# A change to a kernel

A Trainium2 kernel in raw Bass for eight cores. Each change is traced through the code before it is run; then its result is given, and at the end why.

## The inputs

From the reference program:

~~~python
kernel_name = 'mk_sandwich_d1_jaxref_1024_a1d1f6'
def setup_inputs(seed: int = 0):
    np.random.seed(seed)
    _w = jnp.asarray
    def _L0_attn_setup():
        import math
        import jax, jax.numpy as jnp
        import numpy as np
        B, T, E, H, L = (2, 2048, 1024, 16, 1024)
        key = jax.random.key(seed)
        ks = jax.random.split(key, 11)
        w = lambda k, shape: jax.random.normal(k, shape, jnp.float32) * 0.02
        return {'x': jax.random.normal(ks[0], (B, T, E), jnp.float32), 'Wq': w(ks[1], (E, E)), 'bq': jnp.zeros((E,), jnp.float32), 'Wk': w(ks[2], (E, E)), 'bk': jnp.zeros((E,), jnp.float32), 'Wv': w(ks[3], (E, E)), 'bv': jnp.zeros((E,), jnp.float32), 'Wl': w(ks[4], (E, L)), 'bl': jnp.zeros((L,), jnp.float32), 'Wo': w(ks[5], (L, E)), 'bo': jnp.zeros((E,), jnp.float32)}
    _L0_attn_in = _L0_attn_setup()
    def _L0_ffn_setup():
        import jax, jax.numpy as jnp
        import numpy as np
        B, S, D = (8, 4096, 1024)
        E, R, K = (6, 16, 2)
        key = jax.random.key(seed)
        ks = jax.random.split(key, 9)
        sc = 0.02
        return {'x': jax.random.normal(ks[0], (B, S, D), jnp.float32), 'base_W': jax.random.normal(ks[1], (D, D), jnp.float32) * sc, 'base_b': jax.random.normal(ks[2], (D,), jnp.float32) * sc, 'shared_A': jax.random.normal(ks[3], (R, D), jnp.float32) * sc, 'shared_B': jax.random.normal(ks[4], (D, R), jnp.float32) * sc, 'routed_A': jax.random.normal(ks[5], (E, R, D), jnp.float32) * sc, 'routed_B': jax.random.normal(ks[6], (E, D, R), jnp.float32) * sc, 'router_W': jax.random.normal(ks[7], (E, D), jnp.float32) * sc, 'router_b': jax.random.normal(ks[8], (E,), jnp.float32) * sc}
    _L0_ffn_in = _L0_ffn_setup()
    _d = {
        "L0_attn_x": _L0_attn_in["x"],
        "L0_attn_Wq": _L0_attn_in["Wq"],
        "L0_attn_bq": _L0_attn_in["bq"],
        "L0_attn_Wk": _L0_attn_in["Wk"],
        "L0_attn_bk": _L0_attn_in["bk"],
        "L0_attn_Wv": _L0_attn_in["Wv"],
        "L0_attn_bv": _L0_attn_in["bv"],
        "L0_attn_Wl": _L0_attn_in["Wl"],
        "L0_attn_bl": _L0_attn_in["bl"],
        "L0_attn_Wo": _L0_attn_in["Wo"],
        "L0_attn_bo": _L0_attn_in["bo"],
        "L0_ffn_base_W": _L0_ffn_in["base_W"],
        "L0_ffn_base_b": _L0_ffn_in["base_b"],
        "L0_ffn_shared_A": _L0_ffn_in["shared_A"],
        "L0_ffn_shared_B": _L0_ffn_in["shared_B"],
        "L0_ffn_routed_A": _L0_ffn_in["routed_A"],
        "L0_ffn_routed_B": _L0_ffn_in["routed_B"],
        "L0_ffn_router_W": _L0_ffn_in["router_W"],
        "L0_ffn_router_b": _L0_ffn_in["router_b"],
    }
    _x0 = _d["L0_attn_x"]
    _d["L0_attn_x"] = jax.random.normal(jax.random.fold_in(jax.random.key(seed), 1), (16, 2048, 1024), dtype=_x0.dtype)
    del _x0
    return _d
~~~

## The kernel

This version passes the check below. Parts that the changes do not touch are left out, as marked.

~~~python
import numpy as np
import ml_dtypes
from contextlib import ExitStack
import concourse.bass as bass
import concourse.mybir as mybir
from concourse.bass_utils import run_bass_kernel_spmd
F32 = mybir.dt.float32
BF16 = mybir.dt.bfloat16
U32 = mybir.dt.uint32
AF = mybir.ActivationFunctionType
ALU = mybir.AluOpType
NSEQ = 2
T = 2048
D = 1024
NCH = 8
SLT = 512
EPS = 1e-5
SHIFT = 3.0
# ... lines 19 to 47 stand in the diff
        self.xn, self.xfree, self.xslot = 0, [None] * 6, {}
# ... lines 49 to 55 stand in the diff
        self.k_store, self.v_store, self.k_direct, self.v_direct = {}, {}, {}, {}
        self.u_done = {}
# ... lines 58 to 74 stand in the diff
        self.evn += 1
        return "V" if self.evn % 2 else "S"
    def later(self, dm, st):
        if self.tail:
# ... lines 79 to 86 left out
    def take_x(self, key, last):
        slot = self.xn % (6 if self.front else 3)
# ... lines 89 to 95 left out
    def emit(self, st):
        kind = st[0]
# ... lines 98 to 106 stand in the diff
            self.take_x(st[1:], ("xn", st[1:]))
        elif kind == "ln":
# ... lines 109 to 133 left out
    def group_end(self, key):
        kind = key[0]
        if kind in ("ti", "fv", "v0") or kind == "k" and key[1] == 0:
# ... lines 137 to 148 left out
        elif kind == "v1":
            _, sl, tt, jh = key
            nd = len([j for j in range(jh * 4, jh * 4 + 4) if j in self.whole_pairs])
# ... lines 152 to 176 left out
        elif kind == "y" and key[2] == 1:
            n = key[1]
            self.rstd("y", n)
# ... lines 180 to 186 stand in the diff
    def parts(self, *key):
        cost = {"h": 8 * NA / 512.0}.get(key[0], 1.0)
        return [(cost, key + (i,), None) for i in range(PARTS[key[0]])]
    def run(self, pieces):
        for _, st, _ in pieces:
            self.emit(st)
    def add(self, st, cost=0.0, ready=None):
        self.filler.append((cost, st, ready))
# ... lines 195 to 198 left out
    def within(group, item, at=4):
# ... lines 200 to 239 left out
        for sl in range(3):
# ... lines 241 to 245 left out
        for sl in range(4):
            self.run(self.parts("v0", sl, 0))
        self.front = False
        self.front_fills = list(self.fills)
    def head_pair(self, j):
        out = []
        for sl in range(4):
# ... lines 253 to 266 left out
        for sl in range(4):
# ... lines 268 to 284 left out
        filler = self.filler
        self.need = {}
# ... lines 287 to 295 left out
        self.need[1] = len(filler)
# ... lines 297 to 305 left out
        self.n_in = len(filler)
        self.total0 = cost0()
# ... lines 308 to 312 left out
    def build_second_half(self):
        filler, add, parts, past, held = self.filler, self.add, self.parts, self.past, self.held
# ... lines 315 to 338 left out
        for n in range(NT - 2):
            tu = [(2.0, ("tu", n + 1, 0), past(("l", n + 1), 2))] if n + 1 < NT - 2 else []
# ... lines 341 to 386 left out
        gates(c, 1)
        y0, y1 = held(parts("y", c, 0), lambda: self.tail), parts("y", c, 1)
# ... lines 389 to 414 stand in the diff
                if n_all - len(filler) > n_in:
                    queued += cost
            self.steps.append(("qk", 2 * m))
            self.steps.append(("qk", 2 * m + 1))
            rate = rate_of(m)
            credit = min(credit + rate, 1.6 * rate)
            while filler and credit > 0 and (filler[0][2] is None or filler[0][2]()):
                cost, st, _ = filler.pop(0)
                self.emit(st)
                credit -= cost
# ... lines 425 to 442 stand in the diff
                self.whole_pairs.add(j)
                self.steps.append(("kv", j, tuple(self.k_store.get(j, [])), tuple(self.v_store.get(j, []))))
        elif j == 7 and half is not None:
            self.mark["ul", NT - 2 + half] = self.m
        elif j == 7:
            self.steps.append(("usb", 8 + tq))
            self.u_done[8 + tq] = [self.m]
            if tq % 2 == 1 and tq // 2 + 2 < 4:
                self.later(2, ("ldq", tq // 2 + 2))
    def build_last(self):
        self.tail = True
        self.ring, self.rn = list(range(8)), 0
        filler, emit, parts = self.filler, self.emit, self.parts
# ... lines 456 to 484 left out
def build_nc():
# ... lines 486 to 500 left out
    P = Plan()
    with ExitStack() as ctx:
        base = (nc.sbuf_base + 31) // 32 * 32
        ctx.enter_context(nc.sbuf_tensor("slab", [128, 212480], mybir.dt.uint8))
        def place(name, off, shape, dt):
            return nc.alloc_sbuf_tensor_at(name, [128] + shape, dt, offset=base + off)
# ... lines 507 to 509 left out
        k_sb = place("k_sb", 49152, [NCH, T], BF16)
        wkT_sb = place("wkT_sb", 65536, [NCH, D], BF16)
        v_sb = place("v_sb", 81920, [NCH, VJ], BF16)
        wvT_sb = place("wvT_sb", 98560, [NCH, D], BF16)
        X0 = 115200
        xfm = [place("xfm%d" % i, X0 + 8192 * i, [NCH, SLT], BF16) for i in range(4)]
# ... lines 516 to 529 stand in the diff
        astk = place("astk_sb", X0 + 24576, [NCH, NA], BF16)
        bstk = place("bstk_sb", X0 + 26464, [D], BF16)
        urow = [place("urow%d" % i, X0 + 28544 + 2048 * i, [D], BF16) for i in range(2)]
        wo_sb = place("wo_sb", 0, [NCH, D], BF16)
# ... lines 534 to 541 left out
        tail = {"off": 207488}
# ... lines 543 to 558 left out
        hs = [place("hs%d" % i, bv_off + 480 * i, [120], F32) for i in range(2)]
        hm = [place("hm%d" % i, bv_off + 960 + 256 * i, [128], BF16) for i in range(2)]
        hT = [place("hT%d" % i, bv_off + 1472 + 256 * i, [128], BF16) for i in range(2)]
        lg = [sm("lg%d" % i, [8], F32) for i in range(2)]
# ... lines 563 to 575 stand in the diff
            return ps(key).bitcast(BF16)
        def new(name):
            return ctx.enter_context(nc.semaphore(name))
        full = [new("full%d" % i) for i in range(8)]
        empt = [new("empty%d" % i) for i in range(8)]
        def filled(key):
            b, n = P.at[key]
            return full[b], n
# ... lines 584 to 590 stand in the diff
        rstd = new("rstd")
        zapp, zsum, yapp, ysum = (new(n) for n in ("zapp", "zsum", "yapp", "ysum"))
        zapp_l, zsum_l, yapp_l, ysum_l = (new(n) for n in ("zapp_l", "zsum_l", "yapp_l", "ysum_l"))
        ones_ok, bvlb_ok, gate_v, gate_e, hm_ok = (new(n) for n in ("ones_ok", "bvlb_ok", "gate_v", "gate_e", "hm_ok"))
        q_const, q_bkv, q_wvTa, q_wvTb, q_wq0, q_wq1, q_wo, q_bw, q_lora, q_rows = (
# ... lines 596 to 607 stand in the diff
        FRONT_END = ("fb", "v", 1)
        X0_LAST = ("v0", 3, 7)
# ... lines 610 to 613 left out
        def wsrc(name, lo=0, hi=D):
# ... lines 615 to 622 left out
        block = ctx.enter_context(nc.Block())
        @block.tensor
        def _(t):
            def wait_bank(key):
# ... lines 627 to 634 stand in the diff
                    r.then_inc(full[P.at[key][0]], 1)
            def transposes(key, src):
                pb = psb(key)
# ... lines 638 to 707 stand in the diff
                        t.wait_ge(q_row[h * NCH + k], 16 * ROW2[h])
                        for i in range(NCH):
                            if k == 0 and h == 1:
                                t.wait_ge(empt[i], 1)
                            r = t.matmul(bank(i), wkT_sb[:, k, i * 128:(i + 1) * 128],
                                         wl_sb[:, k, h * 512:(h + 1) * 512], start=(k == 0), stop=(k == NCH - 1))
                            if k == NCH - 1:
                                r.then_inc(full[i], 1)
                elif kind == "fb":
# ... lines 717 to 726 left out
                    r.then_inc(full[P.at[key][0]], 1)
# ... lines 728 to 763 left out
                elif kind == "v0":
                    _, sl, j, i = step
                    if i == 0:
                        if sl == 0 and j == 0:
                            for ii in range(NCH):
                                t.wait_ge(*emptied(("fv", ii, 1)))
# ... lines 770 to 774 left out
                    if i == 7:
                        r.then_inc(full[P.at[key][0]], 1)
                elif kind == "v1":
                    _, sl, tt, jh, k = step
# ... lines 779 to 788 left out
                        wait_bank(key)
                    one(key, k, NCH, 512, bvlb[:, k, :], wo_sb[:, k, h * 512:(h + 1) * 512])
# ... lines 791 to 797 stand in the diff
                        transposes_of = urow[n % 2][:]
                    wait_bank(key)
                    transposes(key, transposes_of)
                elif kind == "z":
                    _, n, h, k = step
                    if k == 0:
                        if h == 0:
                            t.wait_ge(*emptied(("tu", n)))
# ... lines 806 to 815 left out
                elif kind == "h":
                    n = step[1]
                    t.wait_ge(*emptied(("t3", n)))
# ... lines 819 to 843 left out
        def _(v):
# ... lines 845 to 850 left out
            def leave(key, out, in_):
                v.wait_ge(*filled(key))
                v.tensor_copy(out, in_).then_inc(empt[P.at[key][0]], 1)
            def biased(key, out, col, scale):
                v.wait_ge(*filled(key))
                v.tensor_scalar(out, ps(key), col, scale, ALU.add, ALU.mult).then_inc(empt[P.at[key][0]], 1)
# ... lines 857 to 862 left out
            v.wait_ge(q_const, 48)
            for step in P.steps:
# ... lines 865 to 885 stand in the diff
                        if half is not None:
                            o = o[:, half:half + 1, :]
                        if u == 64:
                            v.wait_ge(*filled(X0_LAST))
                        if n4 >= 10 and j == 0:
# ... lines 891 to 897 stand in the diff
                        if P.ev["fk", h, i] == "V":
                            leave(("fk", h, i), wkl_sb[:, i, h * 512:(h + 1) * 512], bank(i))
                elif kind == "fb":
                    _, n, h, _ = step
                    o = (0 if n == "k" else 8) + 4 * h
                    v.wait_ge(*filled(key))
                    v.tensor_tensor(bklc[:, o:o + 4], ps(key)[:, 0:4], bcols[:, 24 + 4 * h:28 + 4 * h],
                                    ALU.add).then_inc(empt[P.at[key][0]], 1)
# ... lines 906 to 908 left out
                elif kind == "ln":
                    _, seq, tt = step
                    slot, count, _ = P.xslot[seq, tt]
# ... lines 912 to 915 left out
                    v.wait_ge(q_x[slot], 16 * count)
                    stats("a", n, 0, xst[slot][:, 0:512])
                    stats("a", n, 1, xst[slot][:, 512:1024])
                elif kind == "ti" and P.ev[key] == "V":
                    _, seq, tt, _ = step
                    if seq == 1 and tt % 4 == 0:
                        v.wait_ge(*filled(FRONT_END if tt < 8 else ("v1", tt // 4 - 2, 3, 1)))
                    leave(key, xfm[xfm_of(seq, tt // 4)][:, :, (tt % 4) * 128:(tt % 4 + 1) * 128],
                          psb(key).rearrange("p (c t) -> p c t", c=NCH))
                elif kind == "k" and last and step[1] == 0 and P.ev[key] == "V":
                    _, _, sl, mo, _ = step
                    if sl == 0 and mo == 0:
                        v.wait_ge(*emptied(("fb", "k", 1)))
                    biased(key, k_sb[:, mo, sl * SLT:(sl + 1) * SLT], bklc[:, mo:mo + 1], 1.0)
                elif kind == "k" and last and step[1] == 1:
                    _, _, sl, mo, _ = step
                    if key in P.kqslot:
                        s, count = P.kqslot[key]
                        if count > 1:
# ... lines 935 to 948 stand in the diff
                    s, count = P.kqslot[key]
                    if count > 1:
                        v.wait_ge(q_kq[s], 16 * (count - 1))
                    else:
                        v.wait_ge(*filled(P.xn_free[2 + s // 2]))
# ... lines 954 to 961 left out
                elif kind == "v1" and last:
                    _, sl, tt, jh, _ = step
                    tok = sl * 4 + tt
                    nd = P.direct[key]
# ... lines 966 to 972 stand in the diff
                        s, count = P.voslot[key]
                        if count > 1:
# ... lines 975 to 979 left out
                    r.then_inc(empt[P.at[key][0]], 1)
                elif kind == "fold_end":
                    for h in range(2):
                        v.wait_ge(*emptied(("fb", "v", h)))
# ... lines 984 to 1016 left out
                elif kind == "zadd":
                    i = step[1]
                    slot, count, _ = P.xslot["u", NT - 1]
# ... lines 1020 to 1083 left out
                elif kind == "y" and last:
# ... lines 1085 to 1089 left out
                    v.tensor_tensor(o, ps(key), bb_t[:, h * 512:(h + 1) * 512],
                                    ALU.add).then_inc(empt[P.at[key][0]], 1)
                    v.wait_ge(*emptied(key))
                    stats("y", n, h, o)
                elif kind == "yadd":
# ... lines 1095 to 1097 left out
                    v.tensor_tensor(o, o, x2[(NT - 1) % 4][:, i * 512:(i + 1) * 512], ALU.add).then_inc(ysum_l, 1)
        @block.scalar
        def _(a):
            def leave(key, out, in_):
                a.wait_ge(*filled(key))
                a.activation(out, in_, AF.Copy).then_inc(empt[P.at[key][0]], 1)
            def halves(kind, n, buf, done):
                for i in range(2):
                    o = buf[:, i * 512:(i + 1) * 512]
                    a.wait_ge(rstd, 3 * P.rs_no[kind, n])
                    a.activation(o, o, AF.Identity, bias=rs[kind][n % 4][:, 2:3],
                                 scale=rs[kind][n % 4][:, 1:2]).then_inc(done, 1)
            for step in P.steps:
# ... lines 1111 to 1119 stand in the diff
                        if P.ev["fk", h, i] == "S":
                            leave(("fk", h, i), wkl_sb[:, i, h * 512:(h + 1) * 512], bank(i))
                elif kind == "fv" and last and P.ev[key] == "S":
                    _, i, h, _ = step
                    leave(key, wvl_sb[:, i, h * 512:(h + 1) * 512], ps(key))
                elif kind == "ln" and step[1] == 0:
                    _, seq, tt = step
                    n, slot = P.ln_no[seq, tt], P.xslot[seq, tt][0]
                    if P.xn_wait[seq, tt]:
                        a.wait_ge(*filled(P.xn_wait[seq, tt]))
                    a.wait_ge(rstd, 3 * P.rs_no["a", n])
                    a.activation(xn[P.xn_slot[seq, tt]][:], xst[slot][:], AF.Identity, bias=rs["a"][n % 4][:, 2:3],
                                 scale=rs["a"][n % 4][:, 1:2]).then_inc(xn0_ok, 1)
# ... lines 1133 to 1136 left out
                elif kind == "k" and last and step[1] == 0 and P.ev[key] == "S":
                    _, _, sl, mo, _ = step
                    a.wait_ge(*emptied(("fb", "k", mo // 4)))
                    a.wait_ge(*filled(key))
                    a.activation(k_sb[:, mo, sl * SLT:(sl + 1) * SLT], ps(key), AF.Identity, bias=bklc[:, mo:mo + 1],
                                 scale=1.0).then_inc(empt[P.at[key][0]], 1)
# ... lines 1143 to 1149 left out
                elif kind == "ln3" and step[1] == NT - 1:
# ... lines 1151 to 1153 left out
                    a.activation(xn3[n % 2][:], x2[n % 4][:], AF.Identity, bias=rs["x"][n % 4][:, 2:3],
                                 scale=rs["x"][n % 4][:, 1:2]).then_inc(xn3_last, 1)
# ... lines 1156 to 1163 left out
        def _(g):
# ... lines 1165 to 1193 left out
            for step in P.steps:
                kind, key = step[0], step[:-1]
                last = kind in PARTS and step[-1] == PARTS[kind] - 1
                if kind == "ln":
                    _, seq, tt = step
                    n, slot = P.ln_no[seq, tt], P.xslot[seq, tt][0]
# ... lines 1200 to 1215 left out
                elif kind == "z" and last and step[2] == 1:
                    n = step[1]
                    slot, count, _ = P.xslot["u", n]
# ... lines 1219 to 1236 left out
                elif kind == "ysum":
                    n = step[1]
                    g.wait_ge(yapp, n + 1)
                    if n == NT - 2:
                        g.wait_ge(hm_ok, NT)
                    g.tensor_tensor(y_sb[n % 2][:], y_sb[n % 2][:], x2[n % 4][:], ALU.add).then_inc(ysum, 1)
        @block.sync
        def _(y):
# ... lines 1245 to 1248 left out
            def load_x(key, seq, tt):
                slot, _, old = P.xslot[key]
                if old is not None and old[0] == "xn":
                    y.wait_ge(*xn_done(*old[1]))
                elif old is not None:
                    y.wait_ge(zsum, old[1] + 1)
                y.dma_start(out=xst[slot][:], in_=dx[seq, tt * 128:(tt + 1) * 128, :]).then_inc(q_x[slot], 16)
            def load_q(sl):
# ... lines 1257 to 1264 stand in the diff
            for step in P.steps:
                kind, key = step[0], step[:-1]
# ... lines 1267 to 1269 left out
                elif kind == "q" and last and step[1] == 1:
                    _, _, sl, mo, _ = step
                    s = P.kqslot[key][0]
                    y.wait_ge(*emptied(key))
                    y.dma_start(out=q_scr[sl, :, mo, :], in_=kq[s][:]).then_inc(q_kq[s], 16)
                elif kind == "k" and last and key in P.kqslot:
                    _, _, sl, mo, _ = step
                    s = P.kqslot[key][0]
                    y.wait_ge(*emptied(key))
                    y.dma_start(out=k_scr[mo, :, sl * SLT:(sl + 1) * SLT], in_=kq[s][:]).then_inc(q_kq[s], 16)
                elif kind == "v1" and last and key in P.voslot:
                    _, sl, tt, jh, _ = step
                    nd, s = P.direct[key], P.voslot[key][0]
                    y.wait_ge(*emptied(key))
                    y.dma_start(out=v_scr[jh * 4 + nd:jh * 4 + 4, :, sl * 4 + tt, :].rearrange("j p c -> p j c"),
                                in_=vout[s][:, nd:4, :]).then_inc(q_vo[s], 16)
                elif kind == "rows":
                    y.wait_ge(*filled(("v1", 2, 3, 1)))
                    for i, dst in enumerate((bo_t, bb_t)):
# ... lines 1289 to 1295 stand in the diff
                        sl = kk[2]
                        y.dma_start(out=k_sb[:, j, sl * SLT:(sl + 1) * SLT],
                                    in_=k_scr[j, :, sl * SLT:(sl + 1) * SLT]).then_inc(q_kl[j], 16)
# ... lines 1299 to 1308 left out
                    load_q(1)
                elif kind == "ldq":
# ... lines 1311 to 1323 stand in the diff
                    n = step[1]
                    p = n // 2
                    if n == 0:
                        y.wait_ge(*filled(IN1_LAST))
# ... lines 1328 to 1334 stand in the diff
                    y.dma_start(out=urow[n % 2][:], in_=u_scr[seq, tt]).then_inc(q_ur[n % 2], 16)
                elif kind == "tu":
# ... lines 1337 to 1342 left out
                elif kind == "yadd":
# ... lines 1344 to 1346 left out
                    y.dma_start(out=dout[seq, tt * 128:(tt + 1) * 128, i * 512:(i + 1) * 512],
                                in_=y_sb[(NT - 1) % 2][:, i * 512:(i + 1) * 512]).then_inc(q_y[(NT - 1) % 2], 16)
            y.wait_ge(q_y[0], 16 * (NT // 2))
            y.wait_ge(q_y[1], 16 * (NT // 2 + 1))
# ... lines 1351 to 1393 left out
~~~

## The check

Each version is built for the chip and then run in the instruction-level simulator with its race detector on. The run must end, and the outputs must be finite and agree with the reference within bounds. A version can fail by a data race, a semaphore race, a deadlock, NaN or inf, wrong values, a read of memory that it has not written, or a refusal by the build. The simulator fills memory that was never written with NaN and refuses most reads of bytes that still belong to an earlier tile. The race detector takes semaphore waits and drains, with what follows from them, as order. Queue order serves between TensorE's matmuls and transposes, except in the row-tile case below; on another engine it does not order a compute instruction's write after an earlier compute instruction's read, whatever the distance. It also counts as data races, when nothing orders them, two engines on one PSUM bank and 32-partition quadrant, reads included; two matmuls from different row tiles of one tiling mode into one bank and quadrant; and two Pool instructions in which different Q7 cores both read or both write the same 16 partitions, the cores being counted from each operand's start partition. A wait on an engine's compute instruction covers its earlier compute instructions. Most reads of SBUF or PSUM bytes last written under another tensor's name are refused, padding included.

## Change 1, to the kernel above

~~~diff
--- before.py
+++ after.py
@@ -19,29 +19,38 @@
 VJ = 16 * 130
 NA = 118
 NT = NSEQ * 16
-NSTEP = NSEQ * 8 * 8 * 8
-NM = NSTEP // 2
 NU = 120
+NI = 16 * 128
+NR = (NI + 4) // 5
+NP = 2 * NR
 PARTS = {"q": 8, "k": 8, "v0": 8, "v1": 8, "fv": 8, "bo": 8, "z": 8, "y": 9, "h": 1,
          "fb": 1, "ti": 1, "tu": 1, "t3": 1, "th": 1}
-SMALL = ("h", "ti", "tu", "t3", "th")
-def where(g):
-    if g < 8 * NU:
-        u, s = divmod(g, 8)
+def where(i):
+    if i < 16 * NU:
+        u, s = divmod(i, 16)
         if u < 64:
-            return u, s, s == 7, 0, u % 8, u // 8, None
-        return u, s, s == 7, 1, (u - 64) // 8, u % 8, None
-    u, s = divmod(g - 8 * NU, 4)
-    return NU + u, s, s == 3, 1, 7, u % 8, u // 8
-def score_end(seq, tq, j):
-    return 8 * ((j * 8 + tq) if seq == 0 else (64 + tq * 8 + j)) + 8
+            return u, s, s == 15, 0, u % 8, u // 8, None
+        return u, s, s == 15, 1, (u - 64) // 8, u % 8, None
+    u, s = divmod(i - 16 * NU, 8)
+    return NU + u, s, s == 7, 1, 7, u % 8, u // 8
+def pack_of(i):
+    r, t = divmod(i, 5)
+    return (2 * r, t) if t < 2 else (2 * r + 1, t - 2)
+def items_of(p):
+    lo = 5 * (p // 2) + (2 if p % 2 else 0)
+    return range(lo, min(lo + (3 if p % 2 else 2), NI))
+PLACES = ((0, 512), (256, 768), (1024, 1280))
+def unit_of(seq, tq, j):
+    return j * 8 + tq if seq == 0 else 64 + tq * 8 + j
+def packs_of(u):
+    return pack_of(16 * u + 15)[0] + 1
 class Plan:
     def __init__(self):
         self.steps = []
         self.at, self.fills = {}, [0] * 8
         self.ring, self.rn = list(range(8)), 0
+        self.open, self.closed, self.closings = set(), {}, 0
         self.front, self.tail, self.evn = True, False, 0
-        self.tail_groups = set()
         self.ev = {}
         self.m = 0
         self.due, self.mark = {}, {}
@@ -49,7 +58,7 @@
         self.xcount = [0] * 6
         self.ln_no, self.xn_slot, self.xn_wait, self.xn_free = {}, {}, {}, [None] * 4
         self.rs_no, self.rs = {}, 0
-        self.kqn, self.kqslot, self.kqcount = 0, {}, [0] * 4
+        self.kqn, self.kqslot, self.kqcount = 0, {}, [0] * 3
         self.von, self.voslot, self.vocount = 0, {}, [0] * 4
         self.whole_pairs = set()
         self.direct = {}
@@ -58,17 +67,21 @@
         self.gate_at, self.gates = {}, 0
         self.filler = []
         self.build()
-    def next_bank(self, big):
-        if len(self.ring) == 2 and not big:
-            return self.ring[self.rn % 2]
+    def next_bank(self):
+        if len(self.ring) == 3:
+            return min((b for b in self.ring if b not in self.open), key=lambda b: self.closed.get(b, 0))
         b = self.ring[self.rn % len(self.ring)]
         self.rn += 1
         return b
     def take(self, key, b):
         self.fills[b] += 1
         self.at[key] = (b, self.fills[b])
-        if self.tail:
-            self.tail_groups.add(key)
+        self.open.add(b)
+    def close(self, key):
+        b = self.at[key][0]
+        self.open.discard(b)
+        self.closings += 1
+        self.closed[b] = self.closings
     def evict_engine(self):
         if not self.front:
             return "V"
@@ -98,9 +111,10 @@
         if kind in PARTS:
             key, part = st[:-1], st[-1]
             if part == 0:
-                self.take(key, self.next_bank(kind not in SMALL))
+                self.take(key, self.next_bank())
             self.steps.append(st)
             if part == PARTS[kind] - 1:
+                self.close(key)
                 self.group_end(key)
             return
         if kind == "px":
@@ -180,7 +194,7 @@
             if n < NT - 3:
                 self.emit(("ysum", n))
     def kq_slot(self, key):
-        s = self.kqn % 4
+        s = self.kqn % 3
         self.kqn += 1
         self.kqcount[s] += 1
         self.kqslot[key] = (s, self.kqcount[s])
@@ -389,26 +403,36 @@
         filler += y0[:8] + y1[:8] + th_of(c) + y0[8:] + y1[8:]
     def build_stream(self):
         filler, n_in = self.filler, self.n_in
-        self.ring, self.rn = [6, 7], 0
-        rate0 = self.total0 / (NM // 2 - 8.0)
+        self.ring = [5, 6, 7]
+        self.open.clear()
+        rate0 = self.total0 / (NR // 2 - 6.0)
         credit = 0.0
         n_all = len(filler)
         part1 = sum(c for c, _, _ in filler[n_in:self.at_late])
         part2 = sum(c for c, _, _ in filler[self.at_late:self.n_mid])
         queued = 0.0
         def rate_of(m):
-            if m < NM // 2:
+            if m < NR // 2:
                 return rate0
             left = part1 - queued
-            if m < NM - 31:
-                return min(max(left, 0.0) / (NM - 31.0 - m), 6.0)
-            if m < NM - 15:
-                return min(max(left + part2, 0.0) / (NM - 15.0 - m), 6.0)
-            return 5.5
-        for m in range(NM):
+            if m < NR - 25:
+                return min(max(left, 0.0) / (NR - 25.0 - m), 7.5)
+            if m < NR - 12:
+                return min(max(left + part2, 0.0) / (NR - 12.0 - m), 7.5)
+            return 6.9
+        def needed(items):
+            for i in items:
+                if i % 128 == 0 and i < 1024:
+                    return self.need.get(i // 128, 0)
+                if i == 1024:
+                    return n_in
+            return 0
+        for m in range(NR):
             self.m = m
             self.tick()
-            while m % 32 == 0 and n_all - len(filler) < (n_in if m == NM // 2 else self.need.get(m // 32, 0)):
+            items = range(5 * m, min(5 * m + 5, NI))
+            must = needed(items)
+            while n_all - len(filler) < must:
                 cost, st, _ = filler.pop(0)
                 self.emit(st)
                 credit -= cost
@@ -425,18 +449,21 @@
                 if n_all - len(filler) > n_in:
                     queued += cost
             if m > 0:
-                self.values(2 * m - 2)
-                self.values(2 * m - 1)
-        self.values(NSTEP - 2)
-        self.values(NSTEP - 1)
-        for m in range(NM, NM + 3):
+                for i in range(5 * m - 5, 5 * m):
+                    self.values(i)
+        for i in range(5 * NR - 5, NI):
+            self.values(i)
+        for m in range(NR, NR + 3):
             self.m = m
             self.tick()
-    def values(self, g):
-        u, s, end, seq, tq, j, half = where(g)
-        self.steps.append(("pv", g))
+    def values(self, i):
+        u, s, end, seq, tq, j, half = where(i)
+        if s == 0:
+            self.take(("av", u), self.next_bank())
+        self.steps.append(("pv", i))
         if not end:
             return
+        self.close(("av", u))
         if seq == 0:
             self.later(1, ("ust", u))
             if tq == 7:
@@ -516,14 +543,15 @@
         X1 = 147968
         wl_sb = place("wl_sb", X1, [NCH, D], BF16)
         q0_sb = [place("q0_sb%d" % i, 164352 + 4096 * i, [T], BF16) for i in range(2)]
-        p_sb = [place("p_sb%d" % i, 172544 + 2048 * i, [1024], BF16) for i in range(4)]
-        xst = [place("xst%d" % i, 180736 + 4096 * i, [D], F32) for i in range(3)]
-        xn = [place("xn%d" % i, 193024 + 2048 * i, [D], BF16) for i in range(2)]
+        p_sb = [place("p_sb%d" % i, 172544 + 5120 * (i // 2) + 2048 * (i % 2), [1536 if i % 2 else 1024], BF16)
+                for i in range(4)]
+        xst = [place("xst%d" % i, 182784 + 4096 * i, [D], F32) for i in range(3)]
+        xn = [place("xn%d" % i, 195072 + 2048 * i, [D], BF16) for i in range(2)]
         xst += [place("xst%d" % (3 + i), 168448 + 4096 * i, [D], F32) for i in range(3)]
-        xn += [place("xn%d" % (2 + i), 197120 + 2048 * i, [D], BF16) for i in range(2)]
-        kq = [place("kq%d" % i, 197120 + 1024 * i, [SLT], BF16) for i in range(4)]
-        vout = [place("vout%d" % i, 201216 + 1056 * i, [4, 130], BF16) for i in range(4)]
-        u0 = [place("u0_%d" % i, 205440 + 512 * i, [2, 128], BF16) for i in range(4)]
+        xn += [place("xn%d" % (2 + i), 199168 + 2048 * i, [D], BF16) for i in range(2)]
+        kq = [place("kq%d" % i, 199168 + 1024 * i, [SLT], BF16) for i in range(3)]
+        u0 = [place("u0_%d" % i, 202240 + 512 * i, [2, 128], BF16) for i in range(2)]
+        vout = [place("vout%d" % i, 203264 + 1056 * i, [4, 130], BF16) for i in range(4)]
         xfm += [place("xfm%d" % (4 + i), X1 + 8192 * i, [NCH, SLT], BF16) for i in range(2)]
         u_sb = [place("u_sb%d" % i, X0 + 4096 * i, [2, D], BF16) for i in range(2)]
         q_sb = [place("q_sb%d" % i, X0 + 8192 + 8192 * i, [NCH, SLT], BF16) for i in range(2)]
@@ -563,13 +591,12 @@
         gt = [sm("gt%d" % i, [48], F32) for i in range(2)]
         gi = [sm("gi%d" % i, [8], U32) for i in range(2)]
         rbias, iota, chalf = small[:, 0:6], small[:, 6:12], small[:, 12:13]
-        sc = [ctx.enter_context(nc.psum_tensor("sc%d" % i, [128, 1024], F32)) for i in range(2)]
-        av = [ctx.enter_context(nc.psum_tensor("av%d" % i, [128, 512], F32)) for i in range(2)]
-        fb = [ctx.enter_context(nc.psum_tensor("fb%d" % i, [128, 512], F32)) for i in range(2)]
+        sc = [ctx.enter_context(nc.psum_tensor("sc%d" % i, [128, 1024 + 512 * i], F32)) for i in range(2)]
+        fb = [ctx.enter_context(nc.psum_tensor("fb%d" % i, [128, 512], F32)) for i in range(3)]
         def bank(i):
-            if i < 4:
-                return sc[i // 2][:, (i % 2) * 512:(i % 2 + 1) * 512]
-            return av[i - 4][:] if i < 6 else fb[i - 6][:]
+            if i < 2:
+                return sc[0][:, i * 512:(i + 1) * 512]
+            return sc[1][:, (i - 2) * 512:(i - 1) * 512] if i < 5 else fb[i - 5][:]
         def ps(key):
             return bank(P.at[key][0])
         def psb(key):
@@ -584,7 +611,7 @@
         def emptied(key):
             b, n = P.at[key]
             return empt[b], n
-        scores, exps, values, norms, recips = (new(n) for n in ("scores", "exps", "values", "norms", "recips"))
+        scores, exps, recips, shared = (new(n) for n in ("scores", "exps", "recips", "shared"))
         xn0_ok, xn1_ok, xn3_ok, xn3_last = (new(n) for n in ("xn0_ok", "xn1_ok", "xn3_ok", "xn3_last"))
         stat = {k: new("stat_" + k) for k in "axzy"}
         aggr = {k: new("aggr_" + k) for k in "axzy"}
@@ -596,12 +623,12 @@
             new("q_" + n) for n in ("const", "bkv", "wvTa", "wvTb", "wq0", "wq1", "wo", "bw", "lora", "rows"))
         q_row = [new("q_row%d" % i) for i in range(2 * NCH)]
         q_x = [new("q_x%d" % i) for i in range(6)]
-        q_kq = [new("q_kq%d" % i) for i in range(4)]
+        q_kq = [new("q_kq%d" % i) for i in range(3)]
         q_vo = [new("q_vo%d" % i) for i in range(4)]
         q_ql = [new("q_ql%d" % i) for i in range(2)]
         q_kl = [new("q_kl%d" % i) for i in range(NCH)]
         q_vl = [new("q_vl%d" % i) for i in range(NCH)]
-        q_u0 = [new("q_u0_%d" % i) for i in range(4)]
+        q_u0 = [new("q_u0_%d" % i) for i in range(2)]
         q_us = [new("q_us%d" % i) for i in range(2)]
         q_ur = [new("q_ur%d" % i) for i in range(2)]
         q_y = [new("q_y%d" % i) for i in range(2)]
@@ -627,8 +654,6 @@
                 b, n = P.at[key]
                 if n > 1:
                     t.wait_ge(empt[b], n - 1)
-                if key in P.tail_groups and b in (4, 5):
-                    t.wait_ge(norms, NU + 11 + b)
             def one(key, i, n, cols, lhs, rhs):
                 r = t.matmul(ps(key)[:, 0:cols], lhs, rhs, start=(i == 0), stop=(i == n - 1))
                 if i == n - 1:
@@ -638,70 +663,88 @@
                 for c in range(NCH):
                     r = t.transpose(pb[:, c * 128:(c + 1) * 128], src[:, c * 128:(c + 1) * 128], identb[:])
                 r.then_inc(full[P.at[key][0]], 1)
+            def wait_operands(i):
+                u, s, _, seq, tq, j, half = where(i)
+                if seq == 0 and tq == 0 and s % 4 == 0:
+                    t.wait_ge(*emptied(("k", 0, s // 4, j)))
+                if seq == 0 and tq % 2 == 0 and s == 0:
+                    t.wait_ge(*emptied(("q", 0, tq // 2, j)))
+                if seq == 1 and tq == 0 and s == 0:
+                    if j in P.k_store:
+                        t.wait_ge(q_kl[j], 16 * len(P.k_store[j]))
+                    for kk in P.k_direct.get(j, []):
+                        t.wait_ge(*emptied(kk))
+                if seq == 1 and tq % 2 == 0 and j == 0 and s == 0:
+                    t.wait_ge(q_ql[(tq // 2) % 2], 16 * (tq // 4 + 1))
+            def score(p, i, h):
+                u, s, _, seq, tq, j, half = where(i)
+                lo = h * 64
+                qa = (q0_sb[j % 2][lo:lo + 64, tq * 256:(tq + 1) * 256] if seq == 0 else
+                      q_sb[(tq // 2) % 2][lo:lo + 64, j, (tq % 2) * 256:(tq % 2 + 1) * 256])
+                n, w = (1, 256) if half is None else (2, 128)
+                if half is not None:
+                    qa = qa[:, half * 128:(half + 1) * 128]
+                o = PLACES[pack_of(i)[1]][h]
+                for ci in range(n):
+                    c = n * s + ci
+                    r = t.matmul(sc[p % 2][:, o + ci * w:o + (ci + 1) * w], k_sb[lo:lo + 64, j, c * 128:(c + 1) * 128],
+                                 qa, start=True, stop=True, tile_position=(lo, 0))
+                return r
             t.wait_ge(q_const, 48)
             for step in P.steps:
                 kind, key = step[0], step[:-1]
                 if kind == "qk":
-                    g = step[1]
-                    u, s, _, seq, tq, j, half = where(g)
-                    slot = g % 2
-                    qa = (q0_sb[j % 2][:, tq * 256:(tq + 1) * 256] if seq == 0 else
-                          q_sb[(tq // 2) % 2][:, j, (tq % 2) * 256:(tq % 2 + 1) * 256])
-                    n, w = (2, 256) if half is None else (4, 128)
-                    if half is not None:
-                        qa = qa[:, half * 128:(half + 1) * 128]
-                    if seq == 0 and tq == 0 and s % 2 == 0:
-                        t.wait_ge(*emptied(("k", 0, s // 2, j)))
-                    if seq == 0 and tq % 2 == 0 and s == 0:
-                        t.wait_ge(*emptied(("q", 0, tq // 2, j)))
-                    if seq == 1 and tq == 0 and s == 0:
-                        if j in P.k_store:
-                            t.wait_ge(q_kl[j], 16 * len(P.k_store[j]))
-                        for kk in P.k_direct.get(j, []):
-                            t.wait_ge(*emptied(kk))
-                    if seq == 1 and tq % 2 == 0 and j == 0 and s == 0:
-                        t.wait_ge(q_ql[(tq // 2) % 2], 16 * (tq // 4 + 1))
-                    if g >= 2:
-                        t.wait_ge(exps, g - 1)
+                    p = step[1]
+                    for i in items_of(p):
+                        wait_operands(i)
+                    if p >= 2:
+                        t.wait_ge(exps, p - 1)
                     else:
-                        t.wait_ge(empt[2 * slot], P.front_fills[2 * slot])
-                        t.wait_ge(empt[2 * slot + 1], P.front_fills[2 * slot + 1])
-                    for ci in range(n):
-                        c = n * s + ci
-                        t.matmul(sc[slot][:, ci * w:(ci + 1) * w], k_sb[0:64, j, c * 128:(c + 1) * 128],
-                                 qa[0:64], start=True, stop=True, tile_position=(0, 0))
-                        r = t.matmul(sc[slot][:, 512 + ci * w:512 + (ci + 1) * w],
-                                     k_sb[64:128, j, c * 128:(c + 1) * 128],
-                                     qa[64:128], start=True, stop=True, tile_position=(64, 0))
+                        for b in ((0, 1), (2, 3, 4))[p]:
+                            t.wait_ge(empt[b], P.front_fills[b])
+                    mine = list(items_of(p))
+                    if len(mine) == 3:
+                        score(p, mine[2], 0).then_inc(shared, 1)
+                        score(p, mine[0], 1)
+                        score(p, mine[0], 0)
+                        score(p, mine[1], 1)
+                        score(p, mine[1], 0)
+                        t.wait_ge(shared, p // 2 + 1)
+                        r = score(p, mine[2], 1)
+                    else:
+                        for i in mine:
+                            score(p, i, 0)
+                            r = score(p, i, 1)
                     r.then_inc(scores, 1)
                 elif kind == "pv":
-                    g = step[1]
-                    u, s, end, seq, tq, j, half = where(g)
-                    n, w, nq = (2, 256, 2) if half is None else (4, 128, 1)
-                    if g >= NSTEP - 2:
-                        t.wait_ge(exps, g + 1)
-                    if seq == 0 and tq == 0 and s % 2 == 0:
-                        t.wait_ge(*emptied(("v0", s // 2, j)))
+                    i = step[1]
+                    u, s, end, seq, tq, j, half = where(i)
+                    p, place_in = pack_of(i)
+                    n, w, nq = (1, 256, 2) if half is None else (2, 128, 1)
+                    if p + 2 >= NP and place_in == 0:
+                        t.wait_ge(exps, p + 1)
+                    if seq == 0 and tq == 0 and s % 4 == 0:
+                        t.wait_ge(*emptied(("v0", s // 4, j)))
                     if seq == 1 and tq == 0 and s == 0:
                         if j in P.v_store:
                             t.wait_ge(q_vl[j], 16 * len(v_quads(P.v_store[j])))
                         for kk in P.v_direct.get(j, [])[-2:]:
                             t.wait_ge(*emptied(kk))
-                    if s == 0 and u >= 2:
-                        t.wait_ge(norms, u - 1)
-                    elif s == 0:
-                        t.wait_ge(empt[4 + u], P.front_fills[4 + u])
+                    if s == 0:
+                        wait_bank(("av", u))
+                    av = ps(("av", u))
                     for ci in range(n):
                         c = n * s + ci
                         for h in range(2):
                             for qh in range(nq):
                                 o = (qh * 2 + h) * 65
-                                p0 = h * 512 + ci * w + qh * 128
-                                r = t.matmul(av[u % 2][:, o:o + 65], p_sb[g % 4][:, p0:p0 + 128],
+                                p0 = PLACES[place_in][h] + ci * w + qh * 128
+                                r = t.matmul(av[:, o:o + 65], p_sb[p % 4][:, p0:p0 + 128],
                                              v_sb[:, j, c * 130 + h * 65:c * 130 + (h + 1) * 65],
                                              start=(s == 0 and h == 0 and ci == 0 and qh == 0),
                                              stop=(end and ci == n - 1), skip_group_check=True)
-                    r.then_inc(values, 1)
+                    if end:
+                        r.then_inc(full[P.at["av", u][0]], 1)
                 elif kind == "fk":
                     h = step[1]
                     for k in range(NCH):
@@ -791,7 +834,7 @@
                 elif kind == "tu":
                     n = step[1]
                     if n >= NT - 2:
-                        t.wait_ge(norms, NU + 8 * (n - NT + 2) + 8)
+                        t.wait_ge(*emptied(("av", NU + 8 * (n - NT + 2) + 7)))
                         transposes_of = u_sb[(n // 2) % 2][:, n % 2, :]
                     else:
                         t.wait_ge(q_ur[n % 2], 16 * (n // 2 + 1))
@@ -865,21 +908,21 @@
                 kind, key = step[0], step[:-1]
                 last = kind in PARTS and step[-1] == PARTS[kind] - 1
                 if kind == "pv":
-                    g = step[1]
-                    u, s, end, seq, tq, j, half = where(g)
+                    u, s, end, seq, tq, j, half = where(step[1])
                     if not end:
                         continue
                     nq = 2 if half is None else 1
-                    a4 = av[u % 2][:, 0:130 * nq].rearrange("p (a c) -> p a c", c=65)
+                    av = ps(("av", u))[:, 0:130 * nq]
+                    a4 = av.rearrange("p (a c) -> p a c", c=65)
                     r2 = rT[u % 2][:, 0:2 * nq]
-                    i0 = av[u % 2][:, 0:130 * nq].rearrange("p (q h c) -> p q h c", q=nq, h=2)[:, :, :, 0:64]
+                    i0 = av.rearrange("p (q h c) -> p q h c", q=nq, h=2)[:, :, :, 0:64]
                     i1 = r2.rearrange("p (q h) -> p q h", q=nq).unsqueeze(3).to_broadcast([128, nq, 2, 64])
-                    v.wait_ge(values, g + 1)
+                    v.wait_ge(*filled(("av", u)))
                     v.reciprocal(r2.unsqueeze(2), a4[:, :, 64:65]).then_inc(recips, 1)
                     if seq == 0:
-                        o = u0[u % 4][:]
-                        if u >= 4:
-                            v.wait_ge(q_u0[u % 4], 16 * (u // 4))
+                        o = u0[u % 2][:]
+                        if u >= 2:
+                            v.wait_ge(q_u0[u % 2], 16 * (u // 2))
                     else:
                         n4 = min(u // 8, 15)
                         o = u_sb[n4 % 2][:, :, j * 128:(j + 1) * 128]
@@ -891,7 +934,7 @@
                             v.wait_ge(q_us[n4 % 2], 16 * ((n4 - 8) // 2))
                     o = o.rearrange("p q (h c) -> p q h c", h=2)
                     v.wait_ge(recips, u + 1)
-                    v.tensor_tensor(o, i0, i1, ALU.mult).then_inc(norms, 1)
+                    v.tensor_tensor(o, i0, i1, ALU.mult).then_inc(empt[P.at["av", u][0]], 1)
                 elif kind == "fk":
                     h = step[1]
                     for i in range(NCH):
@@ -935,14 +978,14 @@
                             v.wait_ge(q_kq[s], 16 * (count - 1))
                         biased(key, kq[s][:], bklc[:, mo:mo + 1], 1.0)
                     else:
-                        v.wait_ge(values, score_end(0, 7, mo))
+                        v.wait_ge(*filled(("av", unit_of(0, 7, mo))))
                         biased(key, k_sb[:, mo, sl * SLT:(sl + 1) * SLT], bklc[:, mo:mo + 1], 1.0)
                 elif kind == "q" and last and step[1] == 0:
                     _, _, sl, mo, _ = step
                     if mo == 1 and sl == 0:
                         v.wait_ge(xn0_ok, 16)
                     if mo > 1:
-                        v.wait_ge(scores, score_end(0, 2 * sl + 1, mo - 2))
+                        v.wait_ge(scores, packs_of(unit_of(0, 2 * sl + 1, mo - 2)))
                     biased(key, q0_sb[mo % 2][:, sl * SLT:(sl + 1) * SLT], bcols[:, mo:mo + 1], 0.125)
                 elif kind == "q" and last:
                     _, _, sl, mo, _ = step
@@ -966,7 +1009,7 @@
                     src = ps(key).rearrange("p (j h c) -> p j h c", j=4, h=2)
                     v.wait_ge(*filled(key))
                     if nd:
-                        v.wait_ge(values, score_end(0, 7, jh * 4 + nd - 1))
+                        v.wait_ge(*filled(("av", unit_of(0, 7, jh * 4 + nd - 1))))
                         dst = v_sb[:, jh * 4:jh * 4 + nd, tok * 130:(tok + 1) * 130]
                         r = v.tensor_copy(dst.rearrange("p j (h c) -> p j h c", h=2)[:, :, :, 0:64], src[:, 0:nd])
                     if nd < 4:
@@ -1111,9 +1154,12 @@
                 kind, key = step[0], step[:-1]
                 last = kind in PARTS and step[-1] == PARTS[kind] - 1
                 if kind == "qk":
-                    g = step[1]
-                    a.wait_ge(scores, g + 1)
-                    a.activation(p_sb[g % 4][:], sc[g % 2][:], AF.Exp, bias=-SHIFT, scale=1.0).then_inc(exps, 1)
+                    p = step[1]
+                    out, in_ = p_sb[p % 4][:], sc[p % 2][:]
+                    if p == NP - 1:
+                        out, in_ = (o[:, 0:1024].rearrange("p (h c) -> p h c", c=512)[:, :, 0:256] for o in (out, in_))
+                    a.wait_ge(scores, p + 1)
+                    a.activation(out, in_, AF.Exp, bias=-SHIFT, scale=1.0).then_inc(exps, 1)
                 elif kind == "fk":
                     h = step[1]
                     for i in range(NCH):
@@ -1257,8 +1303,8 @@
                 if sl < 2:
                     y.wait_ge(*filled(X0_LAST))
                 else:
-                    y.wait_ge(scores, score_end(1, 2 * (sl - 2) + 1, 7))
-                for s in range(4):
+                    y.wait_ge(scores, packs_of(unit_of(1, 2 * (sl - 2) + 1, 7)))
+                for s in range(3):
                     y.wait_ge(q_kq[s], 16 * max(P.kqslot["q", 1, sl, mo][1] for mo in range(NCH)
                                                 if P.kqslot["q", 1, sl, mo][0] == s))
                 y.dma_start(out=q_sb[sl % 2][:], in_=q_scr[sl]).then_inc(q_ql[sl % 2], 16)
@@ -1289,7 +1335,7 @@
                         y.dma_start(out=dst[:], in_=drows[i:i + 1, :].to_broadcast([128, D])).then_inc(q_rows, 16)
                 elif kind == "kv":
                     _, j, ks, vs = step
-                    y.wait_ge(values, score_end(0, 7, j))
+                    y.wait_ge(*filled(("av", unit_of(0, 7, j))))
                     for kk in ks:
                         s, count = P.kqslot[kk]
                         y.wait_ge(q_kq[s], 16 * count)
@@ -1311,13 +1357,13 @@
                     load_q(step[1])
                 elif kind == "ust":
                     u = step[1]
-                    _, _, _, _, tq, j, _ = where(8 * u)
-                    y.wait_ge(norms, u + 1)
+                    tq, j = u % 8, u // 8
+                    y.wait_ge(*emptied(("av", u)))
                     y.dma_start(out=u_scr[0, 2 * tq:2 * tq + 2, :, j * 128:(j + 1) * 128].rearrange("t p c -> p t c"),
-                                in_=u0[u % 4][:]).then_inc(q_u0[u % 4], 16)
+                                in_=u0[u % 2][:]).then_inc(q_u0[u % 2], 16)
                 elif kind == "usb":
                     n4 = step[1]
-                    y.wait_ge(norms, 8 * n4 + 8)
+                    y.wait_ge(*emptied(("av", 8 * n4 + 7)))
                     y.dma_start(out=u_scr[1, 2 * (n4 - 8):2 * (n4 - 8) + 2].rearrange("t p c -> p t c"),
                                 in_=u_sb[n4 % 2][:]).then_inc(q_us[n4 % 2], 16)
                 elif kind == "lu":
@@ -1328,7 +1374,7 @@
                     if n >= 2:
                         y.wait_ge(*filled(("tu", n - 2)))
                     if n < 16:
-                        y.wait_ge(q_u0[p % 4], 16 * ((56 + p) // 4 + 1))
+                        y.wait_ge(q_u0[p % 2], 16 * ((56 + p) // 2 + 1))
                     else:
                         y.wait_ge(q_us[p % 2], 16 * ((p - 8) // 2 + 1))
                     seq, tt = tile_of(n)
~~~

### Trace

1. The diff in order.
 - Constants: rounds of five items replace pairs of `g`. NI=2048, NR=410, NP=820. `where` now counts items, and `pack_of`, `items_of`, `PLACES`, `unit_of` and `packs_of` are new.
 - Plan: `open`/`closed` bank tracking, least-recently-closed choice in a ring of three, 3 kq slots.
 - `build_stream`: ring [5,6,7], `needed`, and `values` taking an `("av", u)` group.
 - SBUF: p_sb, xst, xn, kq, u0 and vout move; u0 goes 4 to 2, kq 4 to 3.
 - PSUM: sc0 has 2 banks, sc1 3, fb 3.
 - Semaphores: `values` and `norms` go, `shared` comes.
 - PE: `wait_operands`, `score`, pv into a ring bank. `norms` becomes `emptied(("av", u))`, `values` becomes `filled(...)`, and q0/load_q waits use `packs_of`.
 - ACT: a short exp for pack 819.

2. Index maps. Item 0 gives (pack 0, place 0), item 2 (1,0), item 4 (1,2). Item 1024 has r=204, t=4, so (409,2). Item 2047 has r=409, t=2, so (819,0). Pack 819 is `range(2047, 2048)`, one item. Units: 120*16=1920 items, then 16 half units of 8 items, total 2048. A full unit has 16 chunks of 128 keys; a half unit has 8 items of two chunks. The maps agree.

3. SBUF bytes. p_sb starts at 172544, 174592, 177664 and 179712, ending at 182784, where xst0 starts. xst ends at 195072, xn0-1 at 199168. kq runs 199168..202240, u0 ..203264, vout ..207488, which is `tail["off"]`. xn2-3 cover 199168..203264, so vout and any columns preset there stay clear. PSUM is 4096+6144+3*2048=16384 bytes, exactly eight banks.

4. u0 now lies over xn3 (201216..203264). Does the first u0 write race with the reads of xn3? V first does `v.wait_ge(*filled(("av", u)))`. That PE matmul follows the front `ti` transposes, which read xn3, and the wait covers earlier PE instructions. kq2 lies in xn3 and waits `P.xn_free[2 + 2 // 2]`, which is xn_free[3]. Kq0-1 wait xn_free[2]. The name rule holds: the normalisation writes all of u0 before its DMA.

5. Odd packs. Places 0 and 1 put head 0 in bank 2 and head 1 in bank 3. Place 2 puts both heads in bank 4 (columns 1024 and 1280). Two row tiles in one bank is what the Trainium skill's PSUM page says raises a collision. Here `score(p, mine[2], 0).then_inc(shared, 1)` comes first, then `t.wait_ge(shared, p // 2 + 1)` before head 1: value 1 for p=1, 409 for p=817. All odd packs up to 817 have three items; 819 takes the else branch. Across packs, head 1 of p-2 is behind exp p-2 through `exps >= p-1`. `start=True` clears bits only, and each score is a single matmul, so no sum is lost.

6. exp. Even packs fill 1024 columns, odd ones 1536, so the whole tensor is written before the exp. Pack 819 writes 0:256 and 512:768, and its exp reads just those. The generator unpacks into two APs. pv reads p_sb at `PLACES[place_in][h] + ci*w + qh*128`, at most 1280+128+128=1536.

7. pv after exp. Round m runs qk 2m+1, which waits exps >= 2m, so packs through 2m-1 are done; pv then handles items 5m-5..5m-1, packs 2m-2 and 2m-1. The last packs 818 and 819 wait 819 and 820 at their place 0 (items 2045, 2047). Exp p overwrites p_sb[p%4], last read by pv of pack p-4; that pv precedes qk p on PE, and exp waits `scores >= p+1`.

8. rT. `norms` used to hold PE until unit u-2 was normalised. Now bank choice may give av u a bank unrelated to u-2. Does reciprocal u overwrite rT[u%2] while the multiply of u-2 reads it? At unit u-1 V waits `recips >= u`, and reciprocal u-1 is behind the multiply of u-2 in V's queue. A wait on it covers that multiply. Ordered without `norms`.

9. Ring of three. Can `min` see no bank? In the stream one multi-part filler, one single-part nested group and one av can be open, which is three. The interleaved y0/y1 plus `th` would be four, but `held(parts("y", c, 0), lambda: self.tail)` keeps it for the tail's ring of eight. `at=4` nesting matches the earlier ring of two: a second open big group plus a small one would already have blocked there. The builders of other filler are left out.

10. Bank reuse. av is a counted fill: `wait_bank` uses empt n-1 and the multiply increments empt. Its reciprocal read is earlier on V. The front counts are included. In the tail, banks 0-4 have no score count in empt, but PE has waited exps 820, so their readers are finished; banks 5-7 go through empt. `start` on the first av matmul clears bits in a bank it owns alone.

11. Straddling packs. Pack 409 holds items 1022, 1023, 1024, so it waits on seq 1's k for j=0 and q before the last seq 0 scores. `needed` forces n_in filler at m=204, before qk 408. k for j=0 depends on av unit 7, long done; undone pairs go through kq stores, loaded by `kv` later. No cycle. For load_q(3), unit 95 ends at item 1535 in pack 614 with item 1536, which needs q_ql[0] >= 32, the earlier load_q(2). Load_q(2) waits pack 511, which ends at 1279 with no straddle.

12. Two u0 slots. V at unit u waits `16 * (u // 2)`, the store of u-2. That `ust` is queued one round after its unit, and a unit lasts 3.2 rounds, so it precedes in step order. `lu` waits `16*((56+p)//2+1)` on slot p%2, and 56 is even, so it is the right store. At most one store per slot is in flight.

13. kq of three: `max` in load_q needs each slot among eight q stores; consecutive allocation hits all three. The k stores could interleave; an alternating order also hits all.

14. Weighing. The riskiest new access is the two row tiles in bank 4, closed by `t.wait_ge(shared, p // 2 + 1)`; the next is rT, closed by `recips`. What remains is hidden filler gating and hidden uses of removed names. No printed line shows a fault, so a pass is forecast.

Verdict before the run: it passes the check (chance of passing: 79 in 100).

### Result

The version passed the check.

## Why change 1 passed

A near version failed with a data race:

~~~text
PsumBankConflict: PSUM bank conflict (core 0): PE WRITE(sc0) and the earlier PE WRITE(sc0) both use PSUM bank 2, partitions 0-31, and nothing orders them: the earlier instruction is PE instruction #683 and engine PE is only synchronized with PE instructions through #616. PSUM collision: two Tensor Engine matmuls from different row tiles (stationary operands at SBUF partitions 0 and 64, tiling mode 64x128) write the same PSUM bank quadrant (partitions 0-127 and 0-127) without ordering. The PE array runs different row tiles of one tiling mode concurrently; on trn2 this is NRT error 1004 (PSUM_COLLISION) at 4 or more fp32 columns per matmul and silently wrong sums at 1-2 columns.
[cut]
~~~

From that version to this one (the hunks that bear on the fault; 5 others are left out):

~~~diff
--- before.py
+++ after.py
@@ -36,8 +36,9 @@
 def pack_of(i):
     r, t = divmod(i, 5)
-    return (2 * r, t) if t < 3 else (2 * r + 1, t - 3)
-def pack_ends(i):
-    return i % 5 in (2, 4)
-PLACES = (((0, 512), (1024, 768), (256, 1280)), ((0, 512), (256, 768)))
+    return (2 * r, t) if t < 2 else (2 * r + 1, t - 2)
+def items_of(p):
+    lo = 5 * (p // 2) + (2 if p % 2 else 0)
+    return range(lo, min(lo + (3 if p % 2 else 2), NI))
+PLACES = ((0, 512), (256, 768), (1024, 1280))
 def unit_of(seq, tq, j):
     return j * 8 + tq if seq == 0 else 64 + tq * 8 + j
@@ -611,5 +612,5 @@
             b, n = P.at[key]
             return empt[b], n
-        scores, exps, recips = (new(n) for n in ("scores", "exps", "recips"))
+        scores, exps, recips, shared = (new(n) for n in ("scores", "exps", "recips", "shared"))
         xn0_ok, xn1_ok, xn3_ok, xn3_last = (new(n) for n in ("xn0_ok", "xn1_ok", "xn3_ok", "xn3_last"))
         stat = {k: new("stat_" + k) for k in "axzy"}
@@ -663,42 +664,57 @@
                     r = t.transpose(pb[:, c * 128:(c + 1) * 128], src[:, c * 128:(c + 1) * 128], identb[:])
                 r.then_inc(full[P.at[key][0]], 1)
+            def wait_operands(i):
+                u, s, _, seq, tq, j, half = where(i)
+                if seq == 0 and tq == 0 and s % 4 == 0:
+                    t.wait_ge(*emptied(("k", 0, s // 4, j)))
+                if seq == 0 and tq % 2 == 0 and s == 0:
+                    t.wait_ge(*emptied(("q", 0, tq // 2, j)))
+                if seq == 1 and tq == 0 and s == 0:
+                    if j in P.k_store:
+                        t.wait_ge(q_kl[j], 16 * len(P.k_store[j]))
+                    for kk in P.k_direct.get(j, []):
+                        t.wait_ge(*emptied(kk))
+                if seq == 1 and tq % 2 == 0 and j == 0 and s == 0:
+                    t.wait_ge(q_ql[(tq // 2) % 2], 16 * (tq // 4 + 1))
+            def score(p, i, h):
+                u, s, _, seq, tq, j, half = where(i)
+                lo = h * 64
+                qa = (q0_sb[j % 2][lo:lo + 64, tq * 256:(tq + 1) * 256] if seq == 0 else
+                      q_sb[(tq // 2) % 2][lo:lo + 64, j, (tq % 2) * 256:(tq % 2 + 1) * 256])
+                n, w = (1, 256) if half is None else (2, 128)
+                if half is not None:
+                    qa = qa[:, half * 128:(half + 1) * 128]
+                o = PLACES[pack_of(i)[1]][h]
+                for ci in range(n):
+                    c = n * s + ci
+                    r = t.matmul(sc[p % 2][:, o + ci * w:o + (ci + 1) * w], k_sb[lo:lo + 64, j, c * 128:(c + 1) * 128],
+                                 qa, start=True, stop=True, tile_position=(lo, 0))
+                return r
             t.wait_ge(q_const, 48)
             for step in P.steps:
                 kind, key = step[0], step[:-1]
                 if kind == "qk":
-                    i = step[1]
-                    u, s, _, seq, tq, j, half = where(i)
-                    p, place_in = pack_of(i)
-                    qa = (q0_sb[j % 2][:, tq * 256:(tq + 1) * 256] if seq == 0 else
-                          q_sb[(tq // 2) % 2][:, j, (tq % 2) * 256:(tq % 2 + 1) * 256])
-                    n, w = (1, 256) if half is None else (2, 128)
-                    if half is not None:
-                        qa = qa[:, half * 128:(half + 1) * 128]
-                    if seq == 0 and tq == 0 and s % 4 == 0:
-                        t.wait_ge(*emptied(("k", 0, s // 4, j)))
-                    if seq == 0 and tq % 2 == 0 and s == 0:
-                        t.wait_ge(*emptied(("q", 0, tq // 2, j)))
-                    if seq == 1 and tq == 0 and s == 0:
-                        if j in P.k_store:
-                            t.wait_ge(q_kl[j], 16 * len(P.k_store[j]))
-                        for kk in P.k_direct.get(j, []):
-                            t.wait_ge(*emptied(kk))
-                    if seq == 1 and tq % 2 == 0 and j == 0 and s == 0:
-                        t.wait_ge(q_ql[(tq // 2) % 2], 16 * (tq // 4 + 1))
-                    if place_in == 0 and p >= 2:
+                    p = step[1]
+                    for i in items_of(p):
+                        wait_operands(i)
+                    if p >= 2:
                         t.wait_ge(exps, p - 1)
-                    elif place_in == 0:
-                        for b in ((0, 1, 2), (3, 4))[p]:
+                    else:
+                        for b in ((0, 1), (2, 3, 4))[p]:
                             t.wait_ge(empt[b], P.front_fills[b])
-                    oa, ob = PLACES[p % 2][place_in]
-                    for ci in range(n):
-                        c = n * s + ci
-                        t.matmul(sc[p % 2][:, oa + ci * w:oa + (ci + 1) * w], k_sb[0:64, j, c * 128:(c + 1) * 128],
-                                 qa[0:64], start=True, stop=True, tile_position=(0, 0))
-                        r = t.matmul(sc[p % 2][:, ob + ci * w:ob + (ci + 1) * w],
-                                     k_sb[64:128, j, c * 128:(c + 1) * 128],
-                                     qa[64:128], start=True, stop=True, tile_position=(64, 0))
-                    if pack_ends(i):
-                        r.then_inc(scores, 1)
+                    mine = list(items_of(p))
+                    if len(mine) == 3:
+                        score(p, mine[2], 0).then_inc(shared, 1)
+                        score(p, mine[0], 1)
+                        score(p, mine[0], 0)
+                        score(p, mine[1], 1)
+                        score(p, mine[1], 0)
+                        t.wait_ge(shared, p // 2 + 1)
+                        r = score(p, mine[2], 1)
+                    else:
+                        for i in mine:
+                            score(p, i, 0)
+                            r = score(p, i, 1)
+                    r.then_inc(scores, 1)
                 elif kind == "pv":
                     i = step[1]
@@ -723,5 +739,5 @@
                             for qh in range(nq):
                                 o = (qh * 2 + h) * 65
-                                p0 = PLACES[p % 2][place_in][h] + ci * w + qh * 128
+                                p0 = PLACES[place_in][h] + ci * w + qh * 128
                                 r = t.matmul(av[:, o:o + 65], p_sb[p % 4][:, p0:p0 + 128],
                                              v_sb[:, j, c * 130 + h * 65:c * 130 + (h + 1) * 65],
~~~

The place most likely to break is PSUM bank 4, the third bank of `sc[1]`. An odd pack's third item sits at `PLACES[2] = (1024, 1280)`, so head 0 (`tile_position` row 0) and head 1 (row 64) both write that bank on all partitions. The deciding rule is in the message and in the Trainium skill's PSUM page: two matmuls from different row tiles of one tiling mode may not write one bank and quadrant unordered, and queue order does not help across such row tiles. The kernel orders them: `score(p, mine[2], 0).then_inc(shared, 1)` comes first, four other matmuls (for whole units) follow, then `t.wait_ge(shared, p // 2 + 1)` stands before `score(p, mine[2], 1)`. Only odd packs up to 817 have three items, and each adds one to `shared`, so the count meets `p // 2 + 1` exactly.

The near version kept three items in the even packs with `((0, 512), (1024, 768), (256, 1280))`. Item 1 put head 0 at column 1024 and item 2 put head 1 at 1280, both in `sc0`'s third bank, bank 2, with no wait for the first before the second. That is the pair the message describes: row tiles 0 and 64, bank 2, PE synchronized only through #616. Elsewhere the two heads of a pack lie in different banks.

On a chip. No chip run of this version is shown, and a pass in the simulator leaves that open.

The trace in hindsight. The forecast was right. Step 5 decided it: it found the shared bank, the signal on head 0 and the wait before head 1, with the right counts (1 at p=1, 409 at p=817). Recounts of bytes, banks, packs and the `exps` waits agree with the code. No printed line contradicts a step. The run settles for the simulator the doubts about the u0 overlay, the `rT` reuse without `norms` and the two u0 slots. Step 9 rested on left-out filler builders and on a guess from the old ring of two; step 13 guessed the order of k and q stores. The pass shows that the build found a free bank each time, and that `max` met no empty slot.

To carry over. When attention scores of two row-tiled heads are repacked into fewer PSUM banks, list for each pack which row tile writes which bank, and where two row tiles of one tiling mode share a bank and quadrant, look for a semaphore wait or a drain between them, since TensorE queue order does not serve there.
